# A change to a kernel

A Trainium2 kernel in Tile for eight cores. Each change is traced through the code before it is run; then its result is given, and at the end why.

## The kernel

This version passes the check below.

~~~python
import concourse.bass as bass
import concourse.tile as tile
from concourse import mybir
from concourse.libnrt import PhysicalAddress, get_dma_mask_from_physical, logical_to_physical_core_id
from concourse.masks import make_identity
BF = mybir.dt.bfloat16
F32 = mybir.dt.float32
I32 = mybir.dt.int32
U32 = mybir.dt.uint32
ACT = mybir.ActivationFunctionType
OP = mybir.AluOpType
AX = mybir.AxisListType
ET = mybir.EngineType
AXES = ("core_a", "core_b", "hbm")
EPS = 1e-5
def input_shard_spec():
    return {
        "x": (None, AXES, None),
        "ctx_2048": (None, AXES, None),
        "L0_xattn_ssm_kernel": (AXES, None),
        "L0_xattn_D": (AXES,),
    }
def with_ap(ap, dims, extra=0):
    return bass.AP(ap.tensor, ap.offset + extra, [list(ap.ap[0])] + [list(d) for d in dims])
def kernel(tc, ins, outs):
    nc = tc.nc
    x, ctx = ins["x"], ins["ctx_2048"]
    kern, Dv = ins["L0_xattn_ssm_kernel"], ins["L0_xattn_D"]
    gw = ins["L0_ffn_gate_w"]
    wg, wu, wd = ins["L0_ffn_w_gate"], ins["L0_ffn_w_up"], ins["L0_ffn_w_down"]
    sg, su, sd = ins["L0_ffn_sw_gate"], ins["L0_ffn_sw_up"], ins["L0_ffn_sw_down"]
    out = outs[0]
    import contextlib
    with contextlib.ExitStack() as es:
        P = es.enter_context(tc.sbuf_pool(name="persist", bufs=1))
        W = es.enter_context(tc.sbuf_pool(name="weights", bufs=1))
        dram = es.enter_context(tc.tile_pool(name="dram", bufs=1, space=bass.MemoryType.DRAM))
        C = 104
        xt = [P.tile([128, 512], BF, name=f"xt{h}") for h in range(4)]
        ct = [P.tile([128, 512], BF, name=f"ct{h}") for h in range(4)]
        kpad = dram.tile([4, 640], BF, name="kpad")
        zt = P.tile([4, 128], BF, name="zt")
        nc.vector.memset(zt[:], 0.0)
        H = P.tile([128, 4, 512], BF, name="H")
        dcol = P.tile([128, 4], BF, name="dcol")
        def load(eng, dst, src, h):
            eng.dma_start(out=dst[h][:], in_=src[:, h * 8:(h + 1) * 8, :].rearrange("b j l -> j b l"))
        nc.sync.dma_start(out=kpad[:, 128:640], in_=kern[:, :])
        nc.scalar.dma_start(out=kpad[:, 0:128], in_=zt[:])
        k0 = kpad[0:1, 128:640]
        load(nc.sync, ct, ctx, 0)
        load(nc.sync, xt, x, 0)
        load(nc.sync, ct, ctx, 1)
        nc.sync.dma_start(out=H[:], in_=bass.AP(k0.tensor, k0.offset - 127, [[1, 128], [640, 4], [1, 512]]))
        load(nc.sync, xt, x, 1)
        for h in (2, 3):
            load(nc.sync, ct, ctx, h)
            load(nc.sync, xt, x, h)
        nc.gpsimd.dma_start(out=dcol[:], in_=bass.AP(Dv[:].tensor, Dv[:].offset, [[0, 128], [1, 4]]))
        ident = P.tile([128, 128], BF, name="ident")
        make_identity(nc, ident[:])
        anti = P.tile([128, 128], BF, name="anti")
        nc.gpsimd.memset(anti[:], 0.0)
        nc.gpsimd.affine_select(out=anti[:], in_=anti[:], pattern=[[1, 128]], compare_op=OP.not_equal,
                                fill=1.0, base=-127, channel_multiplier=1)
        identf = P.tile([128, 128], F32, name="identf")
        nc.vector.tensor_copy(identf[:], ident[:])
        mhalf = P.tile([128, 1], F32, name="mhalf")
        nc.vector.memset(mhalf[:], -0.5)
        dcolf = P.tile([128, 4], F32, name="dcolf")
        nc.vector.tensor_copy(dcolf[:], dcol[:])
        warm = P.tile([128, 1], F32, name="warm")
        nc.scalar.activation(out=warm[:], in_=mhalf[:], func=ACT.Silu)
        gws = W.tile([128, 4, 8], BF, name="gws")
        nc.gpsimd.dma_start(out=gws[:], in_=gw[:, :].rearrange("(k p) e -> p k e", p=128))
        sgw = W.tile([128, 4, 704], BF, name="sgw")
        suw = W.tile([128, 4, 704], BF, name="suw")
        sdw = W.tile([128, 6, 512], BF, name="sdw")
        nc.sync.dma_start(out=sgw[:], in_=sg[:, :].rearrange("(k p) f -> p k f", p=128))
        nc.sync.dma_start(out=suw[:], in_=su[:, :].rearrange("(k p) f -> p k f", p=128))
        nc.sync.dma_start(out=sdw[:, 0:5, :], in_=sd[0:640, :].rearrange("(k p) f -> p k f", p=128))
        nc.sync.dma_start(out=sdw[64:128, 5, :], in_=sd[640:704, :])
        wgs, wus, wds, wdt = [], [], [], []
        for c in range(4):
            a = W.tile([128, 2, 4, 352], BF, name=f"wg{c}")
            b = W.tile([128, 2, 4, 352], BF, name=f"wu{c}")
            d = W.tile([128, 2, 3, 512], BF, name=f"wd{c}")
            wdt.append(d)
            for i in range(2):
                e = 2 * c + i
                nc.sync.dma_start(out=a[:, i], in_=wg[e].rearrange("(k p) f -> p k f", p=128))
                nc.sync.dma_start(out=b[:, i], in_=wu[e].rearrange("(k p) f -> p k f", p=128))
                nc.sync.dma_start(out=d[:, i, 0:2, :], in_=wd[e][0:256, :].rearrange("(k p) f -> p k f", p=128))
                nc.sync.dma_start(out=d[32:128, i, 2, :], in_=wd[e][256:352, :])
                wgs.append(a[:, i]); wus.append(b[:, i]); wds.append(d[:, i])
        iotaf = P.tile([128, 256], F32, name="iotaf")
        nc.gpsimd.iota(iotaf[:], pattern=[[1, 256]], base=0, channel_multiplier=0, allow_small_or_imprecise_dtypes=True)
        iota0 = P.tile([128, 256], BF, name="iota0")
        nc.vector.tensor_copy(iota0[:], iotaf[:])
        iota1 = P.tile([128, C], BF, name="iota1")
        nc.vector.tensor_scalar(out=iota1[:], in0=iotaf[:, 0:C], scalar1=1.0, scalar2=None, op0=OP.add)
        pcol = P.tile([128, 1], F32, name="pcol")
        nc.gpsimd.iota(pcol[:], pattern=[[0, 1]], base=0, channel_multiplier=1, allow_small_or_imprecise_dtypes=True)
        ones = P.tile([128, 128], BF, name="ones")
        nc.vector.memset(ones[:], 1.0)
        tri = P.tile([128, 128], BF, name="tri")
        nc.gpsimd.affine_select(out=tri[:], in_=ones[:], pattern=[[1, 128]], compare_op=OP.is_gt,
                                fill=0.0, base=0, channel_multiplier=-1)
        io8 = P.tile([128, 2, 8], F32, name="io8")
        nc.gpsimd.iota(io8[:], pattern=[[0, 2], [1, 8]], base=0, channel_multiplier=0, allow_small_or_imprecise_dtypes=True)
        ebase = P.tile([128, 2, 8], F32, name="ebase")
        nc.vector.memset(ebase[:], 2.718281828459045)
        Rm = []
        for g in range(2):
            r = P.tile([128, 2, 8, 4], BF, name=f"Rm{g}")
            nc.vector.tensor_copy(r[:, :, :, 0:1].rearrange("p a b c -> p (a b c)"), pcol[:].to_broadcast([128, 16]))
            for h in range(2):
                nc.vector.memset(r[:, h, :, 1:2], 128.0 * h)
            Rm.append(r)
        stat = P.tile([128, 8, 6], F32, name="stat")
        mv = P.tile([128, 8, 2], F32, name="mv")
        ve = P.tile([128, 8, 1], F32, name="ve")
        rstd = P.tile([128, 8, 1], F32, name="rstd")
        def layernorm(i, src, dst):
            nc.vector.bn_stats(out=stat[:, i, :], in_=src)
            nc.vector.bn_aggr(out=mv[:, i, :], in_=stat[:, i, :])
            nc.vector.tensor_scalar(out=ve[:, i, :], in0=mv[:, i, 1:2], scalar1=EPS, scalar2=None, op0=OP.add)
            nc.gpsimd.tensor_tensor(out=rstd[:, i, :], in0=ve[:, i, :], in1=mhalf[:], op=OP.pow)
            nc.vector.tensor_scalar(out=dst, in0=src, scalar1=mv[:, i, 0:1], scalar2=rstd[:, i, :],
                                    op0=OP.subtract, op1=OP.mult)
        x2 = [P.tile([128, 512], F32, name=f"x2_{h}") for h in range(4)]
        xn = [P.tile([128, 512], BF, name=f"xn{h}") for h in range(4)]
        xnT = [P.tile([128, 4, 256], BF, name=f"xnT{g}") for g in range(2)]
        fin = [P.tile([128, 512], BF, name=f"fin{h}") for h in range(4)]
        comb = [P.tile([128, 2, 8], F32, name=f"comb{g}") for g in range(2)]
        combo = [P.tile([128, 2, 8], F32, name=f"combo{g}") for g in range(2)]
        posm = [P.tile([128, 2, 8], F32, name=f"posm{g}") for g in range(2)]
        flag = P.tile([128, 2], F32, name="flag")
        flagi = P.tile([128, 1], I32, name="flagi")
        ps = es.enter_context(tc.psum_pool(name="ps", bufs=6))
        pacc = es.enter_context(tc.psum_pool(name="pacc", bufs=2))
        F = es.enter_context(tc.sbuf_pool(name="ffn", bufs=2))
        aes = contextlib.ExitStack()
        A = aes.enter_context(tc.sbuf_pool(name="att", bufs=2))
        def lo6(m):
            return 64 if m == 5 else 0
        def lo3(m):
            return 0
        def bank(name="bank"):
            return ps.tile([128, 512], F32, name="bank", tag="bank")
        def bankT():
            return ps.tile([128, 1024], BF, name="bankT", tag="bank")
        G = [P.tile([128, 512], BF, name=f"G{h}") for h in range(4)]
        kTs, qTs, kvs, Ys = {}, {}, {}, {}
        def toep(h):
            gp = bank()
            nc.tensor.matmul(gp[:], lhsT=anti[:], rhs=H[:, h, :], start=True, stop=True)
            nc.scalar.copy(out=G[h][:, 128:512], in_=gp[:, 128:512])
            nc.vector.scalar_tensor_tensor(
                out=G[h][:, 0:128], in0=identf[:], scalar=dcolf[:, h:h + 1], in1=gp[:, 0:128],
                op0=OP.mult, op1=OP.add)
        def wrapT(src, dst):
            tp = bankT()[:, 0:512].rearrange("p (l a b) -> p l a b", l=4, a=8)
            for l in range(4):
                nc.tensor.transpose(tp[:, l].rearrange("p a b -> p (a b)"), src[:, l * 128:(l + 1) * 128], ident[:])
            nc.scalar.copy(out=dst[:, :, 0:8, :], in_=tp)
            nc.gpsimd.tensor_copy(dst[:, :, 8:12, :], dst[:, :, 0:4, :])
        def prepk(h):
            kTs[h] = A.tile([128, 4, 12, 16], BF, name="kT", bufs=4)
            wrapT(ct[h][:], kTs[h])
        def prepq(h):
            qTs[h] = A.tile([128, 4, 12, 16], BF, name="qT", bufs=4)
            q = A.tile([128, 512], BF, name="q")
            layernorm(h, xt[h][:], q[:])
            wrapT(q[:], qTs[h])
        def kvf(h):
            kv = kvs[h] = A.tile([128, 4, 5, 128], BF, name="kv")
            kb = kTs[h][:]
            nc.vector.tensor_tensor(
                out=kv[:], in0=with_ap(kb, [[192, 4], [0, 5], [1, 128]]),
                in1=with_ap(kb, [[192, 4], [16, 5], [1, 128]]), op=OP.mult)
        def conv(h):
            kv = kvs[h]
            Y = Ys[h] = A.tile([128, 4, 5, 128], BF, name="Y")
            B = bank()
            Bv = B[:].rearrange("p (l f) -> p l f", l=4)
            for lt in range(4):
                Aps = bank()
                for mt in range(lt + 1):
                    d = lt - mt
                    lw = G[h][:, d * 128:(d + 1) * 128]
                    nc.tensor.matmul(Aps[:], lhsT=lw, rhs=kv[:, mt, 0:4, :], start=(mt == 0), stop=(mt == lt))
                    nc.tensor.matmul(Bv[:, lt, 0:64], lhsT=lw, rhs=kv[:, mt, 4, 0:64], start=(mt == 0), stop=(mt == lt))
                nc.scalar.copy(out=Y[:, lt, 0:4, :].rearrange("p a b -> p (a b)"), in_=Aps[:])
            nc.scalar.copy(out=Y[:, :, 4, 0:64], in_=Bv[:, :, 0:64])
        def zo(h):
            qT, Y = qTs[h], Ys[h]
            Zp = A.tile([128, 4, 5, 128], BF, name="Zp")
            nc.vector.tensor_tensor(out=Zp[:, :, 0:4, :], in0=with_ap(qT[:], [[192, 4], [16, 4], [1, 128]]), in1=Y[:, :, 0:4, :], op=OP.mult)
            nc.vector.tensor_tensor(out=Zp[:, :, 4, :].rearrange("p l (r f) -> p l r f", r=2),
                                    in0=with_ap(qT[:], [[192, 4], [64, 2], [1, 64]], extra=64),
                                    in1=with_ap(Y[:], [[640, 4], [0, 2], [1, 64]], extra=512), op=OP.mult)
            Zn = A.tile([128, 4, 3, 8, 16], BF, name="Zn")
            Yv = Y[:].rearrange("p l d (j b) -> p l d j b", b=16)
            for d in (1, 2, 3):
                nc.vector.tensor_tensor(out=Zn[:, :, d - 1, d:8, :], in0=qT[:, :, 0:8 - d, :], in1=Yv[:, :, d, 0:8 - d, :], op=OP.mult)
                nc.vector.tensor_tensor(out=Zn[:, :, d - 1, 0:d, :], in0=qT[:, :, 8 - d:8, :], in1=Yv[:, :, d, 8 - d:8, :], op=OP.mult)
            O = pacc.tile([128, 512], F32, name="acc")
            for lt in range(4):
                for e in range(8):
                    lw = Zp[:, lt, e, :] if e < 5 else Zn[:, lt, e - 5].rearrange("p a b -> p (a b)")
                    nc.tensor.matmul(O[:, lt * 128:(lt + 1) * 128], lhsT=lw, rhs=ident[:], start=(e == 0), stop=(e == 7))
            nc.vector.tensor_tensor(out=x2[h][:], in0=O[:], in1=xt[h][:], op=OP.add)
            layernorm(4 + h, x2[h][:], xn[h][:])
        def xT(h):
            tp = bankT()[:, 0:512].rearrange("p (l a) -> p l a", l=4)
            for l in range(4):
                nc.tensor.transpose(tp[:, l], xn[h][:, l * 128:(l + 1) * 128], ident[:])
            nc.scalar.copy(out=xnT[h // 2][:, :, (h % 2) * 128:(h % 2 + 1) * 128], in_=tp)
        idw = {}
        Ss = {}
        def router(g):
            rp = bank()
            lg = rp[:, 0:16].rearrange("p (h e) -> p h e", h=2)
            for h in range(2):
                for k in range(4):
                    nc.tensor.matmul(lg[:, h, :], lhsT=xnT[g][:, k, h * 128:(h + 1) * 128], rhs=gws[:, k, :], start=(k == 0), stop=(k == 3))
            ls = F.tile([128, 2, 8], F32, name="ls")
            nc.vector.tensor_copy(ls[:], lg)
            mx = F.tile([128, 2, 8], F32, name="mx")
            mi = F.tile([128, 2, 8], U32, name="mi")
            for h in range(2):
                nc.vector.max(out=mx[:, h, :], in_=ls[:, h, :])
                nc.vector.max_index(mi[:, h, :], mx[:, h, :], ls[:, h, :])
            mif = F.tile([128, 2, 2], F32, name="mif")
            nc.vector.tensor_copy(mif[:], mi[:, :, 0:2])
            ohs = []
            for k in range(2):
                oh = F.tile([128, 2, 8], F32, name=f"oh{k}")
                nc.vector.tensor_tensor(out=oh[:], in0=io8[:], in1=mif[:, :, k:k + 1].to_broadcast([128, 2, 8]), op=OP.is_equal)
                ohs.append(oh)
            M = F.tile([128, 2, 8], BF, name="M")
            nc.vector.tensor_tensor(out=M[:], in0=ohs[0][:], in1=ohs[1][:], op=OP.add)
            rk = rp[:, 32:48].rearrange("p (h e) -> p h e", h=2)
            nc.tensor.matmul(rk[:, 0, :], lhsT=tri[:], rhs=M[:, 0, :], start=True, stop=True)
            nc.tensor.matmul(rk[:, 1, :], lhsT=ones[:], rhs=M[:, 0, :], start=True, stop=False)
            nc.tensor.matmul(rk[:, 1, :], lhsT=tri[:], rhs=M[:, 1, :], start=False, stop=True)
            nc.tensor.matmul(rp[:, 64:72], lhsT=ones[:], rhs=M[:, 0, :], start=True, stop=False)
            nc.tensor.matmul(rp[:, 64:72], lhsT=ones[:], rhs=M[:, 1, :], start=False, stop=True)
            nc.vector.scalar_tensor_tensor(out=posm[g][:], in0=rk, scalar=1.0, in1=M[:], op0=OP.add, op1=OP.mult)
            S = Ss[g] = F.tile([128, 2, 8, C], BF, name="S")
            for e in range(8):
                for h in range(2):
                    nc.vector.tensor_scalar(out=S[:, h, e, :], in0=iota1[:], scalar1=posm[g][:, h, e:e + 1], scalar2=None, op0=OP.is_equal)
            nc.vector.tensor_reduce(out=flag[:, g:g + 1], in_=rp[:, 64:72], op=OP.max, axis=AX.X)
            ex = F.tile([128, 2, 8], F32, name="ex")
            nc.vector.tensor_tensor(out=ex[:], in0=mx[:], in1=mx[:, :, 0:1].to_broadcast([128, 2, 8]), op=OP.subtract)
            nc.gpsimd.tensor_tensor(out=ex[:], in0=ebase[:], in1=ex[:], op=OP.pow)
            sm = F.tile([128, 2, 1], F32, name="sm")
            nc.vector.tensor_reduce(out=sm[:], in_=ex[:], op=OP.add, axis=AX.X)
            nc.vector.reciprocal(sm[:], sm[:])
            wk = F.tile([128, 2, 2], F32, name="wk")
            nc.vector.tensor_tensor(out=wk[:], in0=ex[:, :, 0:2], in1=sm[:].to_broadcast([128, 2, 2]), op=OP.mult)
            t0 = F.tile([128, 2, 8], F32, name="t0")
            nc.vector.tensor_tensor(out=comb[g][:], in0=ohs[0][:], in1=wk[:, :, 0:1].to_broadcast([128, 2, 8]), op=OP.mult)
            nc.vector.tensor_tensor(out=t0[:], in0=ohs[1][:], in1=wk[:, :, 1:2].to_broadcast([128, 2, 8]), op=OP.mult)
            nc.vector.tensor_tensor(out=comb[g][:], in0=comb[g][:], in1=t0[:], op=OP.add)
            c4 = comb[g][:].rearrange("p h (e o) -> p h e o", o=1)
            nc.vector.tensor_copy(Rm[g][:, :, :, 2:3], c4)
            nc.vector.tensor_tensor(out=Rm[g][:, :, :, 3:4], in0=c4, in1=Rm[g][:, :, :, 2:3], op=OP.subtract)
            nc.vector.scalar_tensor_tensor(out=combo[g][:], in0=posm[g][:], scalar=float(C), in1=comb[g][:], op0=OP.is_gt, op1=OP.mult)
            ip = bank()
            for e in range(8):
                for h in range(2):
                    nc.tensor.matmul(ip[0:C, e * 4:e * 4 + 4], lhsT=S[:, h, e, :], rhs=Rm[g][:, h, e, :], start=(h == 0), stop=(h == 1))
            idw[g] = F.tile([128, 8, 2], F32, name="idw")
            nc.vector.tensor_reduce(out=idw[g][0:C], in_=ip[0:C, 0:32].rearrange("p (e a b) -> p e a b", e=8, a=2), op=OP.add, axis=AX.X)
        acc = {}
        shT = {}
        def shared_gu(g):
            hT = shT[g] = F.tile([128, 6, 256], BF, name="shT", bufs=2)
            for m in range(6):
                o = m * 128 if m < 5 else 576
                p = bank()
                for k in range(4):
                    nc.tensor.matmul(p[:, 0:256], lhsT=sgw[:, k, o:o + 128], rhs=xnT[g][:, k, :], start=(k == 0), stop=(k == 3))
                for k in range(4):
                    nc.tensor.matmul(p[:, 256:512], lhsT=suw[:, k, o:o + 128], rhs=xnT[g][:, k, :], start=(k == 0), stop=(k == 3))
                sl = F.tile([128, 256], BF, name="sl")
                nc.scalar.activation(out=sl[:], in_=p[:, 0:256], func=ACT.Silu)
                nc.vector.tensor_tensor(out=hT[:, m, :], in0=p[:, 256:512], in1=sl[:], op=OP.mult)
        def shared_down(g):
            for t in range(2):
                a = acc[g, t] = pacc.tile([128, 512], F32, name="acc")
                for m in range(6):
                    nc.tensor.matmul(a[:], lhsT=shT[g][lo6(m):, m, t * 128:(t + 1) * 128], rhs=sdw[lo6(m):, m, :], start=(m == 0), stop=False)
        xgT, hTs, ys, STs = {}, {}, {}, {}
        def disp(g, e):
            p = bank()
            pv = p[:, 0:4 * C].rearrange("p (k c) -> p k c", k=4)
            for k in range(4):
                for h in range(2):
                    nc.tensor.matmul(pv[:, k, :], lhsT=xn[2 * g + h][:, k * 128:(k + 1) * 128], rhs=Ss[g][:, h, e, :], start=(h == 0), stop=(h == 1))
            xg = xgT[g, e] = F.tile([128, 4, C], BF, name="xg", bufs=3)
            nc.vector.tensor_copy(xg[:], pv)
            ST = STs[g, e] = F.tile([128, 256], BF, name="ST", bufs=3)
            nc.vector.tensor_scalar(out=ST[0:C], in0=iota0[0:C], scalar1=idw[g][0:C, e, 0:1], scalar2=None, op0=OP.is_equal)
        def gateup(g, e):
            pg, pu = bank(), bank()
            for (p, w) in ((pg, wgs[e]), (pu, wus[e])):
                for m in range(3):
                    o = m * 128 if m < 2 else 224
                    for k in range(4):
                        nc.tensor.matmul(p[:, m * C:(m + 1) * C], lhsT=w[:, k, o:o + 128], rhs=xgT[g, e][:, k, :], start=(k == 0), stop=(k == 3))
            sl = F.tile([128, 3 * C], BF, name="slr")
            nc.scalar.activation(out=sl[:], in_=pg[:, 0:3 * C], func=ACT.Silu)
            hT = hTs[g, e] = F.tile([128, 3, C], BF, name="hTr")
            nc.vector.tensor_tensor(out=hT[:].rearrange("p m c -> p (m c)"), in0=pu[:, 0:3 * C], in1=sl[:], op=OP.mult)
        def down(g, e):
            p = bank()
            for m in range(3):
                nc.tensor.matmul(p[0:C, :], lhsT=hTs[g, e][:, m, :], rhs=wds[e][:, m, :], start=(m == 0), stop=(m == 2))
            y = ys[g, e] = F.tile([128, 512], BF, name="y", bufs=3)
            nc.scalar.activation(out=y[0:C], in_=p[0:C, :], func=ACT.Copy, scale=idw[g][0:C, e, 1:2])
        def combine(g, e):
            for t in range(2):
                nc.tensor.matmul(acc[g, t][:], lhsT=STs[g, e][0:C, t * 128:(t + 1) * 128], rhs=ys[g, e][0:C, :], start=False, stop=(e == 7))
        def routed(g, lo, hi):
            for i in range(lo, hi + (3 if hi == 8 else 0)):
                if i < 8: disp(g, i)
                if 0 <= i - 1 < 8: gateup(g, i - 1)
                if 0 <= i - 2 < 8: down(g, i - 2)
                if 0 <= i - 3 < 8: combine(g, i - 3)
        def final(g):
            for t in range(2):
                h = 2 * g + t
                nc.vector.tensor_tensor(out=fin[h][:], in0=acc[g, t][:], in1=x2[h][:], op=OP.add)
        prepk(0); kvf(0); prepk(1); toep(0); prepq(0); conv(0); kvf(1); toep(1); prepq(1); prepk(2)
        zo(0); conv(1); kvf(2); toep(2); prepq(2); prepk(3)
        zo(1); conv(2); xT(0); kvf(3); toep(3); prepq(3)
        zo(2); conv(3); xT(1)
        for c in range(4):
            nc.gpsimd.memset(wdt[c][0:32, :, 2, :], 0.0)
        zo(3); router(0); shared_gu(0); xT(2); xT(3); router(1)
        shared_down(0)
        routed(0, 0, 4)
        nc.vector.tensor_tensor(out=flag[:, 0:1], in0=flag[:, 0:1], in1=flag[:, 1:2], op=OP.max)
        nc.vector.tensor_scalar(out=flagi[:], in0=flag[:, 0:1], scalar1=float(C) + 0.5, scalar2=None, op0=OP.is_gt)
        rv = nc.values_load(flagi[0:1, 0:1], engines=(ET.PE, ET.Activation, ET.DVE), min_val=0, max_val=1)
        with tc.If(rv > 0):
            for g in range(2):
                for e in range(8):
                    hT = F.tile([128, 3, 256], BF, name="ohT")
                    for m in range(3):
                        o = m * 128 if m < 2 else 224
                        p = bank()
                        for k in range(4):
                            nc.tensor.matmul(p[:, 0:256], lhsT=wgs[e][:, k, o:o + 128], rhs=xnT[g][:, k, :], start=(k == 0), stop=(k == 3))
                        for k in range(4):
                            nc.tensor.matmul(p[:, 256:512], lhsT=wus[e][:, k, o:o + 128], rhs=xnT[g][:, k, :], start=(k == 0), stop=(k == 3))
                        sl = F.tile([128, 256], BF, name="sl")
                        nc.scalar.activation(out=sl[:], in_=p[:, 0:256], func=ACT.Silu)
                        nc.vector.tensor_tensor(out=hT[:, m, :], in0=p[:, 256:512], in1=sl[:], op=OP.mult)
                    for t in range(2):
                        p = bank()
                        for m in range(3):
                            nc.tensor.matmul(p[:], lhsT=hT[:, m, t * 128:(t + 1) * 128], rhs=wds[e][:, m, :], start=(m == 0), stop=(m == 2))
                        nc.vector.scalar_tensor_tensor(out=x2[2 * g + t][:], in0=p[:], scalar=combo[g][:, t, e:e + 1], in1=x2[2 * g + t][:], op0=OP.mult, op1=OP.add)
        routed(0, 4, 8); final(0)
        shared_gu(1); shared_down(1)
        routed(1, 0, 8); final(1)
        aes.close()
        RP = es.enter_context(tc.sbuf_pool(name="recvp", bufs=1))
        recv = [RP.tile([128, 8, 512], BF, name=f"recv{h}") for h in range(4)]
        for h in range(4):
            nc.gpsimd.memset(recv[h][:], 0.0)
        ov = out[:, :, :].rearrange("b (c h j) l -> c h j b l", c=8, h=4)
        for h in range(4):
            nc.sync.dma_start(out=ov[0, h], in_=fin[h][:])
        with tc.collective(replica_groups=[list(range(8))], shared_outs=[r[:] for r in recv], sems=4) as cc:
            for arm in tc.SwitchCoreId([ET.Pool]):
                rank = arm.logical % 8
                if rank == 0:
                    cc.wait_entry_barrier(synchronizes=[])
                    tot = sum(bin(get_dma_mask_from_physical(
                        logical_to_physical_core_id(arm.logical - rank + c, arm.node_id_4), arm.pa.phys)).count("1") for c in range(1, 8))
                    for h in range(4):
                        cc.wait_inc(cc.sems[h], tot, acquire=[recv[h][:]])
                else:
                    dphys = logical_to_physical_core_id(arm.logical - rank, arm.node_id_4)
                    dpa = PhysicalAddress.from_phys(dphys)
                    mask = get_dma_mask_from_physical(arm.pa.phys, dphys)
                    for h in range(4):
                        cc.remote_dma(recv[h][:, rank, :], fin[h][:], remote_sem=cc.sems[h],
                                      pid=dpa.pnc, routing_id=dpa.rid, dma_engine_mask=mask)
        for h in range(4):
            for c in range(1, 8):
                (nc.sync if c % 2 else nc.scalar).dma_start(out=ov[c, h], in_=recv[h][:, c, :])
~~~

## The check

Each version is built for the chip and then run in the instruction-level simulator with its race detector on. The run must end, and the outputs must be finite and agree with the reference within bounds. A version can fail by a data race, a semaphore race, a deadlock, NaN or inf, wrong values, a read of memory that it has not written, or a refusal by the build. The simulator fills memory that was never written with NaN and refuses most reads of bytes that still belong to an earlier tile. Tile gives a tile its slot at its first write; tiles of one tag take their slots in the order in which the code first writes them, while other ready work may be reordered; a deadlock over slots is found when the kernel is built.

## Change 1, to the kernel above

~~~diff
--- before.py
+++ after.py
@@ -56,7 +56,7 @@
         for h in (2, 3):
             load(nc.sync, ct, ctx, h)
             load(nc.sync, xt, x, h)
-        nc.gpsimd.dma_start(out=dcol[:], in_=bass.AP(Dv[:].tensor, Dv[:].offset, [[0, 128], [1, 4]]))
+        nc.scalar.dma_start(out=dcol[:], in_=bass.AP(Dv[:].tensor, Dv[:].offset, [[0, 128], [1, 4]]))
         ident = P.tile([128, 128], BF, name="ident")
         make_identity(nc, ident[:])
         anti = P.tile([128, 128], BF, name="anti")
@@ -72,7 +72,7 @@
         warm = P.tile([128, 1], F32, name="warm")
         nc.scalar.activation(out=warm[:], in_=mhalf[:], func=ACT.Silu)
         gws = W.tile([128, 4, 8], BF, name="gws")
-        nc.gpsimd.dma_start(out=gws[:], in_=gw[:, :].rearrange("(k p) e -> p k e", p=128))
+        nc.scalar.dma_start(out=gws[:], in_=gw[:, :].rearrange("(k p) e -> p k e", p=128))
         sgw = W.tile([128, 4, 704], BF, name="sgw")
         suw = W.tile([128, 4, 704], BF, name="suw")
         sdw = W.tile([128, 6, 512], BF, name="sdw")
@@ -121,11 +121,12 @@
         mv = P.tile([128, 8, 2], F32, name="mv")
         ve = P.tile([128, 8, 1], F32, name="ve")
         rstd = P.tile([128, 8, 1], F32, name="rstd")
-        def layernorm(i, src, dst):
+        def ln_a(i, src):
             nc.vector.bn_stats(out=stat[:, i, :], in_=src)
             nc.vector.bn_aggr(out=mv[:, i, :], in_=stat[:, i, :])
             nc.vector.tensor_scalar(out=ve[:, i, :], in0=mv[:, i, 1:2], scalar1=EPS, scalar2=None, op0=OP.add)
             nc.gpsimd.tensor_tensor(out=rstd[:, i, :], in0=ve[:, i, :], in1=mhalf[:], op=OP.pow)
+        def ln_b(i, src, dst):
             nc.vector.tensor_scalar(out=dst, in0=src, scalar1=mv[:, i, 0:1], scalar2=rstd[:, i, :],
                                     op0=OP.subtract, op1=OP.mult)
         x2 = [P.tile([128, 512], F32, name=f"x2_{h}") for h in range(4)]
@@ -164,15 +165,19 @@
             for l in range(4):
                 nc.tensor.transpose(tp[:, l].rearrange("p a b -> p (a b)"), src[:, l * 128:(l + 1) * 128], ident[:])
             nc.scalar.copy(out=dst[:, :, 0:8, :], in_=tp)
-            nc.gpsimd.tensor_copy(dst[:, :, 8:12, :], dst[:, :, 0:4, :])
-        def prepk(h):
+            nc.vector.tensor_copy(dst[:, :, 8:12, :], dst[:, :, 0:4, :])
+        qn = {}
+        def tk(h):
             kTs[h] = A.tile([128, 4, 12, 16], BF, name="kT", bufs=4)
             wrapT(ct[h][:], kTs[h])
-        def prepq(h):
+        def qa(h):
+            ln_a(h, xt[h][:])
+        def qb(h):
+            qn[h] = A.tile([128, 512], BF, name="q")
+            ln_b(h, xt[h][:], qn[h][:])
+        def tq(h):
             qTs[h] = A.tile([128, 4, 12, 16], BF, name="qT", bufs=4)
-            q = A.tile([128, 512], BF, name="q")
-            layernorm(h, xt[h][:], q[:])
-            wrapT(q[:], qTs[h])
+            wrapT(qn[h][:], qTs[h])
         def kvf(h):
             kv = kvs[h] = A.tile([128, 4, 5, 128], BF, name="kv")
             kb = kTs[h][:]
@@ -193,7 +198,8 @@
                     nc.tensor.matmul(Bv[:, lt, 0:64], lhsT=lw, rhs=kv[:, mt, 4, 0:64], start=(mt == 0), stop=(mt == lt))
                 nc.scalar.copy(out=Y[:, lt, 0:4, :].rearrange("p a b -> p (a b)"), in_=Aps[:])
             nc.scalar.copy(out=Y[:, :, 4, 0:64], in_=Bv[:, :, 0:64])
-        def zo(h):
+        Zs, Os = {}, {}
+        def z(h):
             qT, Y = qTs[h], Ys[h]
             Zp = A.tile([128, 4, 5, 128], BF, name="Zp")
             nc.vector.tensor_tensor(out=Zp[:, :, 0:4, :], in0=with_ap(qT[:], [[192, 4], [16, 4], [1, 128]]), in1=Y[:, :, 0:4, :], op=OP.mult)
@@ -205,13 +211,19 @@
             for d in (1, 2, 3):
                 nc.vector.tensor_tensor(out=Zn[:, :, d - 1, d:8, :], in0=qT[:, :, 0:8 - d, :], in1=Yv[:, :, d, 0:8 - d, :], op=OP.mult)
                 nc.vector.tensor_tensor(out=Zn[:, :, d - 1, 0:d, :], in0=qT[:, :, 8 - d:8, :], in1=Yv[:, :, d, 8 - d:8, :], op=OP.mult)
-            O = pacc.tile([128, 512], F32, name="acc")
+            Zs[h] = (Zp, Zn)
+        def o(h):
+            Zp, Zn = Zs[h]
+            O = Os[h] = pacc.tile([128, 512], F32, name="acc")
             for lt in range(4):
                 for e in range(8):
                     lw = Zp[:, lt, e, :] if e < 5 else Zn[:, lt, e - 5].rearrange("p a b -> p (a b)")
                     nc.tensor.matmul(O[:, lt * 128:(lt + 1) * 128], lhsT=lw, rhs=ident[:], start=(e == 0), stop=(e == 7))
-            nc.vector.tensor_tensor(out=x2[h][:], in0=O[:], in1=xt[h][:], op=OP.add)
-            layernorm(4 + h, x2[h][:], xn[h][:])
+        def fx(h):
+            nc.vector.tensor_tensor(out=x2[h][:], in0=Os[h][:], in1=xt[h][:], op=OP.add)
+            ln_a(4 + h, x2[h][:])
+        def xnf(h):
+            ln_b(4 + h, x2[h][:], xn[h][:])
         def xT(h):
             tp = bankT()[:, 0:512].rearrange("p (l a) -> p l a", l=4)
             for l in range(4):
@@ -219,28 +231,35 @@
             nc.scalar.copy(out=xnT[h // 2][:, :, (h % 2) * 128:(h % 2 + 1) * 128], in_=tp)
         idw = {}
         Ss = {}
-        def router(g):
-            rp = bank()
+        R = [dict() for _ in range(2)]
+        def logits(g):
+            rp = R[g]["rp"] = bank()
             lg = rp[:, 0:16].rearrange("p (h e) -> p h e", h=2)
             for h in range(2):
                 for k in range(4):
                     nc.tensor.matmul(lg[:, h, :], lhsT=xnT[g][:, k, h * 128:(h + 1) * 128], rhs=gws[:, k, :], start=(k == 0), stop=(k == 3))
             ls = F.tile([128, 2, 8], F32, name="ls")
             nc.vector.tensor_copy(ls[:], lg)
-            mx = F.tile([128, 2, 8], F32, name="mx")
+            mx = R[g]["mx"] = F.tile([128, 2, 8], F32, name="mx")
             mi = F.tile([128, 2, 8], U32, name="mi")
             for h in range(2):
                 nc.vector.max(out=mx[:, h, :], in_=ls[:, h, :])
+            ex = R[g]["ex"] = F.tile([128, 2, 8], F32, name="ex")
+            nc.vector.tensor_tensor(out=ex[:], in0=mx[:], in1=mx[:, :, 0:1].to_broadcast([128, 2, 8]), op=OP.subtract)
+            nc.gpsimd.tensor_tensor(out=ex[:], in0=ebase[:], in1=ex[:], op=OP.pow)
+            for h in range(2):
                 nc.vector.max_index(mi[:, h, :], mx[:, h, :], ls[:, h, :])
             mif = F.tile([128, 2, 2], F32, name="mif")
             nc.vector.tensor_copy(mif[:], mi[:, :, 0:2])
-            ohs = []
+            ohs = R[g]["ohs"] = []
             for k in range(2):
                 oh = F.tile([128, 2, 8], F32, name=f"oh{k}")
                 nc.vector.tensor_tensor(out=oh[:], in0=io8[:], in1=mif[:, :, k:k + 1].to_broadcast([128, 2, 8]), op=OP.is_equal)
                 ohs.append(oh)
-            M = F.tile([128, 2, 8], BF, name="M")
+            M = R[g]["M"] = F.tile([128, 2, 8], BF, name="M")
             nc.vector.tensor_tensor(out=M[:], in0=ohs[0][:], in1=ohs[1][:], op=OP.add)
+        def ranks(g):
+            rp, M = R[g]["rp"], R[g]["M"]
             rk = rp[:, 32:48].rearrange("p (h e) -> p h e", h=2)
             nc.tensor.matmul(rk[:, 0, :], lhsT=tri[:], rhs=M[:, 0, :], start=True, stop=True)
             nc.tensor.matmul(rk[:, 1, :], lhsT=ones[:], rhs=M[:, 0, :], start=True, stop=False)
@@ -248,14 +267,13 @@
             nc.tensor.matmul(rp[:, 64:72], lhsT=ones[:], rhs=M[:, 0, :], start=True, stop=False)
             nc.tensor.matmul(rp[:, 64:72], lhsT=ones[:], rhs=M[:, 1, :], start=False, stop=True)
             nc.vector.scalar_tensor_tensor(out=posm[g][:], in0=rk, scalar=1.0, in1=M[:], op0=OP.add, op1=OP.mult)
-            S = Ss[g] = F.tile([128, 2, 8, C], BF, name="S")
-            for e in range(8):
-                for h in range(2):
-                    nc.vector.tensor_scalar(out=S[:, h, e, :], in0=iota1[:], scalar1=posm[g][:, h, e:e + 1], scalar2=None, op0=OP.is_equal)
             nc.vector.tensor_reduce(out=flag[:, g:g + 1], in_=rp[:, 64:72], op=OP.max, axis=AX.X)
-            ex = F.tile([128, 2, 8], F32, name="ex")
-            nc.vector.tensor_tensor(out=ex[:], in0=mx[:], in1=mx[:, :, 0:1].to_broadcast([128, 2, 8]), op=OP.subtract)
-            nc.gpsimd.tensor_tensor(out=ex[:], in0=ebase[:], in1=ex[:], op=OP.pow)
+            Ss[g] = F.tile([128, 2, 8, C], BF, name="S")
+        def selS(g, e):
+            for h in range(2):
+                nc.vector.tensor_scalar(out=Ss[g][:, h, e, :], in0=iota1[:], scalar1=posm[g][:, h, e:e + 1], scalar2=None, op0=OP.is_equal)
+        def soft(g):
+            ex, ohs = R[g]["ex"], R[g]["ohs"]
             sm = F.tile([128, 2, 1], F32, name="sm")
             nc.vector.tensor_reduce(out=sm[:], in_=ex[:], op=OP.add, axis=AX.X)
             nc.vector.reciprocal(sm[:], sm[:])
@@ -269,17 +287,20 @@
             nc.vector.tensor_copy(Rm[g][:, :, :, 2:3], c4)
             nc.vector.tensor_tensor(out=Rm[g][:, :, :, 3:4], in0=c4, in1=Rm[g][:, :, :, 2:3], op=OP.subtract)
             nc.vector.scalar_tensor_tensor(out=combo[g][:], in0=posm[g][:], scalar=float(C), in1=comb[g][:], op0=OP.is_gt, op1=OP.mult)
+        def ids(g):
             ip = bank()
             for e in range(8):
                 for h in range(2):
-                    nc.tensor.matmul(ip[0:C, e * 4:e * 4 + 4], lhsT=S[:, h, e, :], rhs=Rm[g][:, h, e, :], start=(h == 0), stop=(h == 1))
+                    nc.tensor.matmul(ip[0:C, e * 4:e * 4 + 4], lhsT=Ss[g][:, h, e, :], rhs=Rm[g][:, h, e, :], start=(h == 0), stop=(h == 1))
             idw[g] = F.tile([128, 8, 2], F32, name="idw")
             nc.vector.tensor_reduce(out=idw[g][0:C], in_=ip[0:C, 0:32].rearrange("p (e a b) -> p e a b", e=8, a=2), op=OP.add, axis=AX.X)
         acc = {}
         shT = {}
-        def shared_gu(g):
-            hT = shT[g] = F.tile([128, 6, 256], BF, name="shT", bufs=2)
-            for m in range(6):
+        def sg_(g, ms):
+            if 0 in ms:
+                shT[g] = F.tile([128, 6, 256], BF, name="shT", bufs=2)
+            hT = shT[g]
+            for m in ms:
                 o = m * 128 if m < 5 else 576
                 p = bank()
                 for k in range(4):
@@ -289,8 +310,8 @@
                 sl = F.tile([128, 256], BF, name="sl")
                 nc.scalar.activation(out=sl[:], in_=p[:, 0:256], func=ACT.Silu)
                 nc.vector.tensor_tensor(out=hT[:, m, :], in0=p[:, 256:512], in1=sl[:], op=OP.mult)
-        def shared_down(g):
-            for t in range(2):
+        def sd_(g, ts):
+            for t in ts:
                 a = acc[g, t] = pacc.tile([128, 512], F32, name="acc")
                 for m in range(6):
                     nc.tensor.matmul(a[:], lhsT=shT[g][lo6(m):, m, t * 128:(t + 1) * 128], rhs=sdw[lo6(m):, m, :], start=(m == 0), stop=False)
@@ -303,6 +324,7 @@
                     nc.tensor.matmul(pv[:, k, :], lhsT=xn[2 * g + h][:, k * 128:(k + 1) * 128], rhs=Ss[g][:, h, e, :], start=(h == 0), stop=(h == 1))
             xg = xgT[g, e] = F.tile([128, 4, C], BF, name="xg", bufs=3)
             nc.vector.tensor_copy(xg[:], pv)
+        def selT(g, e):
             ST = STs[g, e] = F.tile([128, 256], BF, name="ST", bufs=3)
             nc.vector.tensor_scalar(out=ST[0:C], in0=iota0[0:C], scalar1=idw[g][0:C, e, 0:1], scalar2=None, op0=OP.is_equal)
         def gateup(g, e):
@@ -314,7 +336,7 @@
                         nc.tensor.matmul(p[:, m * C:(m + 1) * C], lhsT=w[:, k, o:o + 128], rhs=xgT[g, e][:, k, :], start=(k == 0), stop=(k == 3))
             sl = F.tile([128, 3 * C], BF, name="slr")
             nc.scalar.activation(out=sl[:], in_=pg[:, 0:3 * C], func=ACT.Silu)
-            hT = hTs[g, e] = F.tile([128, 3, C], BF, name="hTr")
+            hT = hTs[g, e] = F.tile([128, 3, C], BF, name="hTr", bufs=3)
             nc.vector.tensor_tensor(out=hT[:].rearrange("p m c -> p (m c)"), in0=pu[:, 0:3 * C], in1=sl[:], op=OP.mult)
         def down(g, e):
             p = bank()
@@ -325,25 +347,33 @@
         def combine(g, e):
             for t in range(2):
                 nc.tensor.matmul(acc[g, t][:], lhsT=STs[g, e][0:C, t * 128:(t + 1) * 128], rhs=ys[g, e][0:C, :], start=False, stop=(e == 7))
-        def routed(g, lo, hi):
-            for i in range(lo, hi + (3 if hi == 8 else 0)):
-                if i < 8: disp(g, i)
-                if 0 <= i - 1 < 8: gateup(g, i - 1)
-                if 0 <= i - 2 < 8: down(g, i - 2)
-                if 0 <= i - 3 < 8: combine(g, i - 3)
         def final(g):
             for t in range(2):
                 h = 2 * g + t
                 nc.vector.tensor_tensor(out=fin[h][:], in0=acc[g, t][:], in1=x2[h][:], op=OP.add)
-        prepk(0); kvf(0); prepk(1); toep(0); prepq(0); conv(0); kvf(1); toep(1); prepq(1); prepk(2)
-        zo(0); conv(1); kvf(2); toep(2); prepq(2); prepk(3)
-        zo(1); conv(2); xT(0); kvf(3); toep(3); prepq(3)
-        zo(2); conv(3); xT(1)
-        for c in range(4):
-            nc.gpsimd.memset(wdt[c][0:32, :, 2, :], 0.0)
-        zo(3); router(0); shared_gu(0); xT(2); xT(3); router(1)
-        shared_down(0)
-        routed(0, 0, 4)
+        mg = tc.manual_schedule(engines={ET.PE, ET.DVE, ET.Activation})
+        mg.__enter__()
+        tk(0); qa(0); kvf(0); tk(1); toep(0); qb(0); tq(0)
+        conv(0); qa(1); kvf(1); toep(1); qb(1); tq(1); tk(2)
+        conv(1); z(0); o(0); kvf(2); fx(0); qa(2); xnf(0); qb(2); tq(2); toep(2); tk(3)
+        conv(2); z(1); xT(0); o(1); kvf(3); fx(1); qa(3); xnf(1); qb(3); tq(3); toep(3)
+        conv(3); z(2); xT(1); logits(0); o(2); fx(2)
+        sg_(0, [0, 1, 2]); ranks(0); xnf(2); z(3); selS(0, 0); selS(0, 1)
+        sg_(0, [3]); xT(2); o(3); fx(3); selS(0, 2); selS(0, 3); soft(0)
+        sg_(0, [4, 5]); disp(0, 0); xnf(3); selS(0, 4); selS(0, 5); selS(0, 6); selS(0, 7)
+        disp(0, 1); ids(0); sd_(0, [0]); xT(3); logits(1); gateup(0, 0); selT(0, 0); sd_(0, [1])
+        ranks(1); soft(1)
+        def step(g, i, extra=None):
+            if i + 2 < 8: disp(g, i + 2)
+            if i + 1 < 8: gateup(g, i + 1)
+            if i + 1 < 8: selT(g, i + 1)
+            if extra: extra()
+            if i < 8: down(g, i)
+            if i >= 1: combine(g, i - 1)
+        for i in range(6):
+            step(0, i, lambda: selS(1, i))
+        step(0, 6, lambda: (selS(1, 6), selS(1, 7), ids(1), disp(1, 0), sg_(1, [0])))
+        sg_(1, [1]); down(0, 7); combine(0, 6); disp(1, 1); sg_(1, [2, 3]); combine(0, 7)
         nc.vector.tensor_tensor(out=flag[:, 0:1], in0=flag[:, 0:1], in1=flag[:, 1:2], op=OP.max)
         nc.vector.tensor_scalar(out=flagi[:], in0=flag[:, 0:1], scalar1=float(C) + 0.5, scalar2=None, op0=OP.is_gt)
         rv = nc.values_load(flagi[0:1, 0:1], engines=(ET.PE, ET.Activation, ET.DVE), min_val=0, max_val=1)
@@ -366,14 +396,14 @@
                         for m in range(3):
                             nc.tensor.matmul(p[:], lhsT=hT[:, m, t * 128:(t + 1) * 128], rhs=wds[e][:, m, :], start=(m == 0), stop=(m == 2))
                         nc.vector.scalar_tensor_tensor(out=x2[2 * g + t][:], in0=p[:], scalar=combo[g][:, t, e:e + 1], in1=x2[2 * g + t][:], op0=OP.mult, op1=OP.add)
-        routed(0, 4, 8); final(0)
-        shared_gu(1); shared_down(1)
-        routed(1, 0, 8); final(1)
+        final(0); sg_(1, [4, 5]); gateup(1, 0); selT(1, 0); sd_(1, [0, 1])
+        for i in range(7):
+            step(1, i)
+        down(1, 7); combine(1, 6); combine(1, 7); final(1)
+        mg.__exit__(None, None, None)
         aes.close()
         RP = es.enter_context(tc.sbuf_pool(name="recvp", bufs=1))
         recv = [RP.tile([128, 8, 512], BF, name=f"recv{h}") for h in range(4)]
-        for h in range(4):
-            nc.gpsimd.memset(recv[h][:], 0.0)
         ov = out[:, :, :].rearrange("b (c h j) l -> c h j b l", c=8, h=4)
         for h in range(4):
             nc.sync.dma_start(out=ov[0, h], in_=fin[h][:])
~~~

### Trace

1. The hunks, in order.
- `dcol` load: issuer moves from gpsimd to scalar. Same bytes, tile [128,4].
- `gws` load: the same move, [128,4,8].
- `layernorm` splits into `ln_a` (stat, mv, ve, rstd) and `ln_b` (dst).
- `wrapT`: the wrap copy moves from gpsimd to vector. `prepk`/`prepq` become `tk`, `qa`, `qb`, `tq`, with tag `q` held in `qn`.
- `zo` splits into `z`, `o`, `fx`, `xnf` (tags Zp, Zn, acc).
- `router` splits into `logits`, `ranks`, `selS`, `soft`, `ids` (tags bank, mx, ex, M, S, idw).
- `shared_gu`/`shared_down` become `sg_`/`sd_` with index lists. `ST` moves to `selT`, and `hTr` gets bufs=3.
- The driver is rewritten under `tc.manual_schedule` for PE, DVE and Activation. The loop over `wdt[c][0:32, :, 2, :]` disappears.
- After the If: `final(0)`, the rest of `sg_(1)`, then the steps of g=1.
- The memset of `recv[h]` disappears.

2. Are the moved loads legal on the scalar queue? The Trainium skill's DMA page ties casting and accumulation to GpSimd and sends plain copies to SP or ACT. Both destinations are BF. The dtypes of `Dv` and `gw` are not printed, so a cast cannot be settled from these lines. The verdict does not rest on it.

3. Does the split layernorm read anything early? `ln_b` reads `mv[:, i]` and `rstd[:, i]`. For h=0, `qa(0)` precedes `qb(0)`, which precedes `tq(0)`. For h=3, `qa(3)` precedes `qb(3)` and `tq(3)`. For the second norm, `fx(h)` precedes `xnf(h)` in all four cases, the last being `fx(3)` then `xnf(3)` before `xT(3)`. The names agree, and Tile tracks the Pool `pow` result as a dependency. Closed.

4. Is the DVE wrap copy legal? `dst[:, :, 8:12, :]` and `dst[:, :, 0:4, :]` are SBUF bf16 and disjoint, written after the scalar copy of blocks 0:8. Closed.

5. Can in-order issue block on attention slots?
- `Y` has two slots: Y(2) in `conv(2)` needs `z(0)`, which stands earlier. Y(3) needs `z(1)`, also earlier.
- `kv(2)` follows `conv(0)`. `Zp` for `z(3)` needs `o(1)`, which is earlier.
- `acc` has two slots: O(2) needs `fx(0)`, O(3) needs `fx(1)`, `acc[0,0]` needs `fx(2)`, `acc[0,1]` needs `fx(3)`. All stand earlier.
No cycle appears.

6. Do the router and expert slots close?
- `rp` of `logits(0)` occupies one of six banks until `ranks(0)`, with three `sg_` banks between. `logits(1)` is followed by two banks for `gateup(0,0)` before `ranks(1)`.
- `xg` has three slots: `disp(0,3)` in step 1 needs `gateup(0,0)`, issued before step 0. `disp(1,0)` needs `gateup(0,5)`, issued in step 4.
- `ST`: `selT(0,3)` in step 2 needs `combine(0,0)`, issued in step 1. The last of g=0, `selT(0,7)` in step 6, needs `combine(0,4)` from step 5.
- `hTr` with three slots stays ahead of `down` by one.

7. Are all selection matrices written before use? For g=0, `selS` covers 0 to 7 before `ids(0)`. For g=1, steps 0 to 5 write experts 0 to 5 through an immediately called lambda; step 6 writes 6 and 7, then calls `ids(1)`. `sg_(1, [0])` creates `shT[1]`, and 1, 2, 3, then 4, 5 follow before `sd_(1, [0, 1])`. In the If body `o` is rebound to an integer, but every call of the function `o(h)` has already happened. Closed.

8. Who writes `wd` partitions 0 to 31 of chunk 2? Each `d` is `W.tile([128, 2, 3, 512], BF, ...)`. The loads are `d[:, i, 0:2, :]` from rows 0:256 and `d[32:128, i, 2, :]` from rows 256:352, which is 96 rows on partitions 32 to 127. The former writer of partitions 0 to 31 was `nc.gpsimd.memset(wdt[c][0:32, :, 2, :], 0.0)`. The diff deletes it, and no added line writes there. `wdt` is still filled but nothing uses it.

9. Is that region read? `down` keeps `rhs=wds[e][:, m, :]` for m = 0, 1, 2, so m=2 contracts over all 128 partitions. `lhsT=hTs[g, e][:, m, :]` is also full height. In `gateup`, o=224 at m=2, so its first 32 rows are hidden rows 224 to 255, already counted at m=1. Zero weights were needed there to cancel the repeat. `lo3` is not used in `down`. By contrast `sd_` slices both operands with `lo6(m):`, so the unwritten half of `sdw` chunk 5 is skipped.

10. Could another tile have left finite data there? `W` is opened second, has bufs=1 and stays open to the end, and its tiles have distinct names. So 32 partitions × 512 bf16, for both experts of each of the four tiles, are never written by this kernel. The first read is `down(0, 0)` in `step(0, 0)`, unconditional and outside the If. With NaN fill, if that read were let through, rows 0 to C−1 of `p` would become NaN, then `y`, then both `acc[0, t]`.

11. What does the removed `recv` memset carry? On rank 0 the seven slices c=1..7 are written by peers before `wait_inc` passes. On ranks 1 to 7 no printed line writes `recv`, yet the closing loop reads `recv[h][:, c, :]` on every core. Its pool opens after `aes.close()`, so those bytes may be earlier attention tiles. The memset was also a local write into that space ahead of the collective. How the collective treats `shared_outs` is not printed, so the slot and ordering consequences remain unsettled. The missing local data on nonzero ranks is a second fault of the same kind.

12. Weighing. The reordering itself shows no slot cycle and no early read. The certain fault, met on every schedule and every core, is the m=2 matmul of `down(0, 0)` taking weight partitions 0 to 31 that nothing writes. The `recv` read comes later. NaN would follow as the consequence, so a NaN report is the close alternative, but the cause and first event is the unwritten read. The forecast is a failure by reading memory that was never written.

Verdict before the run: it reads memory that it has not written, or goes out of bounds (chance of passing: 3 in 100).

### Result

The version read memory that it had not written, or went out of bounds.

~~~text
concourse.bass_interp.WorkerFailure: Worker process crashed during simulation: 1 (exit code 1), 2 (exit code 1), 3 (exit code 1), 4 (exit code 1), 5 (exit code 1), 6 (exit code 1), 7 (exit code 1), 8 (exit code 1)
Worker 1 raised RuntimeError: Attempt to read data for sbuf tensor wd0_156 (id: 29) accessed memory that's partially uninitialized
(The other workers' errors are in this exception's `raised`, and on stderr.)
~~~

## Trying a fix

Steps 8 to 10 found it: `wd0_156` is the tile `wd0`, read by `down(0, 0)`, and partitions 0 to 31 of its chunk 2 lack zeros. The repair tried here writes them in all four `wdt` tiles. The `recv` memset of step 11 is the same slip and returns too.

~~~diff
--- before.py
+++ after.py
@@ -352,4 +352,6 @@
                 h = 2 * g + t
                 nc.vector.tensor_tensor(out=fin[h][:], in0=acc[g, t][:], in1=x2[h][:], op=OP.add)
+        for c in range(4):
+            nc.gpsimd.memset(wdt[c][0:32, :, 2, :], 0.0)
         mg = tc.manual_schedule(engines={ET.PE, ET.DVE, ET.Activation})
         mg.__enter__()
@@ -405,4 +407,6 @@
         RP = es.enter_context(tc.sbuf_pool(name="recvp", bufs=1))
         recv = [RP.tile([128, 8, 512], BF, name=f"recv{h}") for h in range(4)]
+        for h in range(4):
+            nc.gpsimd.memset(recv[h][:], 0.0)
         ov = out[:, :, :].rearrange("b (c h j) l -> c h j b l", c=8, h=4)
         for h in range(4):
~~~

All 128 weight partitions are now written before `down` reads them, and the zeros cancel the repeated hidden rows 224 to 255. Every core also has defined `recv` bytes before the closing loads. Both memsets run on Pool, outside the three manually ordered engines, and need no new space. The remaining risk is a slot or ordering fault in the new schedule that the early crash hid; steps 5 to 7 found none, so a pass is likely. Chance of passing: 87 in 100.

The patched version passed the check.

The run confirms that the two hunks together pass; neither was tested alone, and the patched version was not run on a chip. "read by `down(0, 0)`" is likely from program order, since the message names no instruction. The patch cures the fault and gives up only the two deletions; the new schedule stays. For `recv`, the closing loop never reads slice 0, so by the printed reads clearing slices 1 to 7 may be enough; that was not run. The try named a slot fault among the risks that the early crash could hide. A deadlock over slots is found when the kernel is built, and the failing version had already been built and was being simulated, so no slot fault could still be hidden.

## Why change 1 failed

The rule comes from the check's statement and from the refusal itself: every byte that a matmul or a DMA reads must have been written. Before the change, the `wdt` memset protected `down` and the same full-height read in the If body, and the `recv` memset gave ranks 1 to 7 local bytes for the closing loads.

A chip would be harmed as well: whatever SBUF held in those weight partitions would be multiplied by the repeated hidden rows and added to the expert output. Not run.

The trace in hindsight. The forecast was right, and by the real cause. Steps 8 and 9 decided it: the deleted writer, then the full-height read at m = 2. Step 10 rightly placed the likely first read in `down(0, 0)`. One clause of step 11 is inexact: `wait_inc` executes no wait of its own here, and it is rank 0's later reads of the acquired `recv[h]` that wait for the count.

Step 2 left the dtypes of the moved loads open. The patched version keeps those loads on the scalar queue and passes, which closes that doubt for the build.

The failing run stopped before the closing reads of `recv`, so the second fault of step 11 was never seen on its own. The patched version restores that memset too, and its pass does not show what happens without it. That the failing version reached the simulator already bears out steps 5 and 6: its schedule has no deadlock over slots. The pass adds that the new order has no early read, race or wrong value that the check finds, as step 7 expected.

To carry over. When a rewritten schedule drops a memset, list which partitions the DMA loads leave unwritten and check whether any later instruction, a matmul or a DMA, still reads them, above all where zero padding cancels an overlapped chunk.
